# A change to a kernel

A Trainium2 kernel in Tile for eight cores. Each change is traced through the code before it is run; then its result is given, and at the end why.

## The inputs

From the reference program:

~~~python
kernel_name = 'mk_conv_preact_d2_conv_nchw96_8468e6'
~~~

The reference program's inputs, by name, type and shape, before any split over the cores:

~~~text
x: bfloat16 [4, 96, 256, 256]
L0_conv_Wq: bfloat16 [96, 96]
L0_conv_bq: bfloat16 [96]
L0_conv_Wk: bfloat16 [96, 96]
L0_conv_bk: bfloat16 [96]
L0_conv_Wv: bfloat16 [96, 96]
L0_conv_bv: bfloat16 [96]
L0_conv_Wp: bfloat16 [96, 96]
L0_conv_bp: bfloat16 [96]
L0_conv_lepe_w: bfloat16 [96, 1, 3, 3]
L0_conv_lepe_b: bfloat16 [96]
L1_conv_in_proj_w: bfloat16 [192, 96]
L1_conv_conv_w: bfloat16 [96, 1, 3, 3]
L1_conv_conv_b: bfloat16 [96]
L1_conv_x_proj_w: bfloat16 [2, 8, 96]
L1_conv_dt_proj_w: bfloat16 [2, 96, 6]
L1_conv_dt_proj_b: bfloat16 [2, 96]
L1_conv_A_logs: bfloat16 [192, 1]
L1_conv_Ds: bfloat16 [192]
L1_conv_out_norm_w: bfloat16 [96]
L1_conv_out_norm_b: bfloat16 [96]
L1_conv_out_proj_w: bfloat16 [96, 96]
L1_conv_scale_w: bfloat16 [1, 96, 1, 1]
~~~

## The kernel

This version passes the check below. Lines that stand in the diff are not repeated here, as marked.

~~~python
# ... lines 1 to 5 stand in the diff
U32 = mybir.dt.uint32
ACT = mybir.ActivationFunctionType
OP = mybir.AluOpType
AX = mybir.AxisListType
ds = bass.ds
C = 96
NB = 16
BW = 2048
# ... lines 14 to 19 stand in the diff
def _ap(t):
    return t.ap() if hasattr(t, "ap") and callable(getattr(t, "ap")) else t
def kernel(tc, ins, outs):
    nc = tc.nc
    x, out = ins["x"], outs[0]
    pid = nc.partition_id()
    par = pid % 2
    npar = 1 - par
    base = (pid // 2) * 2
    wp_cm = tc.sbuf_pool(name="wp", bufs=1)
    wp = wp_cm.__enter__()
    xf = [wp.tile([C, BW], BF, name=f"xf{i}") for i in range(NB)]
# ... lines 32 to 42 stand in the diff
    make_identity(nc, ident[:])
    Gm = wp.tile([C, C], F32, name="Gm")
    def ld(name, ap, shape):
        t = wp.tile(shape, BF, name=name)
        nc.scalar.dma_start(out=t[:], in_=ap)
        return t
    def col(name, key):
        return ld(name, ins[key].rearrange("(c o) -> c o", o=1), [C, 1])
    with tc.sbuf_pool(name="p1", bufs=4) as p1, tc.sbuf_pool(name="pst", bufs=1) as pst:
        ND = 10
        bst = pst.tile([C, ND * 4, 6], F32, name="bst")
        acc = pst.tile([C, 2, NB - ND], F32, name="acc")
        for i in range(NB):
            xin = p1.tile([C, 2, BW], BF, name="xin")
            nc.sync.dma_start(out=xin[:, 0, :], in_=x[0, :, ds(8 * i + par * (120 - 16 * i), 8), :].rearrange("c h w -> c (h w)"))
            nc.gpsimd.tensor_copy(xin[:, 1, :], xin[:, 0, ::-1])
            nc.vector.tensor_copy(xf[i][:], xin[:, ds(par, 1), :].rearrange("c o f -> c (o f)"))
            j = i - (NB - ND)
            if j >= 0:
                for k in range(4):
                    nc.vector.bn_stats(bst[:, j * 4 + k, :], xf[i][:, k * 512:(k + 1) * 512])
            else:
                jk = p1.tile([C, BW], BF, name="jk", bufs=2)
                nc.scalar.activation(jk[:], xf[i][:], ACT.Identity, accum_out=acc[:, 0, i:i + 1])
                jk = p1.tile([C, BW], BF, name="jk", bufs=2)
                nc.scalar.activation(jk[:], xf[i][:], ACT.Square, accum_out=acc[:, 1, i:i + 1])
            xv = xf[i][:].rearrange("c (r f) -> c r f", r=8)
            m1 = p1.tile([C, 4, 256], BF, name="m1", bufs=2)
            nc.vector.tensor_tensor(m1[:], xv[:, 0:4, :], xv[:, 4:8, :], OP.max)
            nc.vector.tensor_tensor(m1[:, 0:2, :], m1[:, 0:2, :], m1[:, 2:4, :], OP.max)
            nc.vector.tensor_tensor(m1[:, 0, :], m1[:, 0, :], m1[:, 1, :], OP.max)
            nc.vector.tensor_reduce(mxf[:, i * 32:(i + 1) * 32], m1[:, 0, :].rearrange("c (w k) -> c w k", k=8), AX.X, OP.max)
        mv = pst.tile([C, 2], F32, name="mv")
        nc.vector.bn_aggr(mv[:], bst[:])
        a2 = pst.tile([C, 2], F32, name="a2")
        nc.vector.tensor_reduce(a2[:], acc[:], AX.X, OP.add)
        nd = float(ND * BW)
        m2 = pst.tile([C, 1], F32, name="m2")
        nc.vector.tensor_tensor(m2[:], mv[:, 0:1], mv[:, 0:1], OP.mult)
        nc.vector.tensor_tensor(mv[:, 1:2], mv[:, 1:2], m2[:], OP.add)
        nc.vector.scalar_tensor_tensor(sums[:], mv[:], nd, a2[:], OP.mult, OP.add)
        Wq = ld("Wq", ins["L0_conv_Wq"][:, :], [C, C])
        Wk = ld("Wk", ins["L0_conv_Wk"][:, :], [C, C])
        Wv = ld("Wv", ins["L0_conv_Wv"][:, :], [C, C])
        Wp = ld("Wp", ins["L0_conv_Wp"][:, :], [C, C])
        bq, bv, bp, lb = (col(n, "L0_conv_" + n) for n in ("bq", "bv", "bp", "lepe_b"))
        tapw = wp.tile([C, 2, 2, 9], BF, name="tapw")
        nc.scalar.dma_start(out=tapw[:, 0, 0, :], in_=ins["L0_conv_lepe_w"].rearrange("c o a b -> c (o a b)"))
        nc.scalar.dma_start(out=tapw[:, 1, 0, :], in_=ins["L1_conv_conv_w"].rearrange("c o a b -> c (o a b)"))
        Win = ld("Win", ins["L1_conv_in_proj_w"].rearrange("(h o) c -> o h c", h=2), [C, 2, C])
        cb = col("cb", "L1_conv_conv_b")
        Wo = ld("Wo", ins["L1_conv_out_proj_w"][:, :], [C, C])
        onw, onb = col("onw", "L1_conv_out_norm_w"), col("onb", "L1_conv_out_norm_b")
        scw = ld("scw", ins["L1_conv_scale_w"].rearrange("a c b d -> c (a b d)"), [C, 1])
        xp6 = wp.tile([6, 2, C], BF, name="xp6")
        dtT = wp.tile([6, 2, C], BF, name="dtT")
        xpT = wp.tile([C, 2, 2], BF, name="xpT")
        dtb = wp.tile([C, 2], BF, name="dtb")
        alog = wp.tile([C, 2], BF, name="alog")
        dsk = wp.tile([C, 2], BF, name="dsk")
        for d, sel in ((0, par), (1, npar)):
            xpw = ins["L1_conv_x_proj_w"][ds(sel, 1), :, :]
            nc.scalar.dma_start(out=xp6[:, d, :], in_=xpw[:, 0:6, :].rearrange("o r c -> (o r) c"))
            nc.scalar.dma_start(out=xpT[:, d, :], in_=xpw[:, 6:8, :].rearrange("o r c -> c (o r)"))
            nc.scalar.dma_start(out=dtT[:, d, :], in_=ins["L1_conv_dt_proj_w"][ds(sel, 1), :, :].rearrange("o c r -> (o r) c"))
            nc.scalar.dma_start(out=dtb[:, d:d + 1], in_=ins["L1_conv_dt_proj_b"][ds(sel, 1), :].rearrange("o c -> c o"))
            nc.scalar.dma_start(out=alog[:, d:d + 1], in_=ins["L1_conv_A_logs"][ds(sel * C, C), :])
            nc.scalar.dma_start(out=dsk[:, d:d + 1], in_=ins["L1_conv_Ds"][ds(sel * C, C)].rearrange("(c o) -> c o", o=1))
    with tc.psum_pool(name="pw", bufs=2) as pw, tc.sbuf_pool(name="sw", bufs=1) as sw:
        def tr(name, src, scale=None):
            ps = pw.tile([C, C], BF, name="trp")
            nc.tensor.transpose(ps[:], src, ident[:C, :C])
            t = wp.tile([C, C], BF, name=name)
            nc.vector.tensor_copy(t[:], ps[:])
            return t
        def mm(name, lhsT, rhs, shape, scale=1.0, dt=BF):
            ps = pw.tile(shape, F32, name="mmp")
            nc.tensor.matmul(ps[:], lhsT, rhs, start=True, stop=True)
            t = wp.tile(shape, dt, name=name)
            nc.vector.tensor_scalar(t[:], ps[:], scale, None, OP.mult)
            return t
        Pg = sw.tile([32, 32, 3], BF, name="Pg")
        nc.vector.tensor_copy(Pg[:], ident[:32, :32].rearrange("p (a o) -> p a o", o=1).to_broadcast([32, 32, 3]))
        pgv = Pg[:].rearrange("p a b -> p (a b)")
        psg = pw.tile([C, C], F32, name="mmp")
        nc.tensor.matmul(psg[:], pgv, pgv, start=True, stop=True)
        nc.vector.tensor_scalar(Gm[:], psg[:], 1.0 / (3 * 65536.0), None, OP.mult)
        WqT, WkT, WvT = tr("WqT", Wq[:]), tr("WkT", Wk[:]), tr("WvT", Wv[:])
        sc = float(C) ** -0.5
        Mqk = mm("Mqk", WqT[:], WkT[:], [C, C], sc)
        bqk = mm("bqk", WkT[:], bq[:], [C, 1], sc, F32)
        Wvp = mm("Wvp", WvT[:], Wp[:], [C, C])
        bsum = sw.tile([C, 1], BF, name="bsum")
        nc.vector.tensor_tensor(bsum[:], bv[:], lb[:], OP.add)
        bout = mm("bout", Wp[:], bsum[:], [C, 1], 1.0, F32)
        nc.vector.tensor_tensor(bout[:], bout[:], bp[:], OP.add)
        taps = wp.tile([C, 2, 9], F32, name="taps")
        nc.vector.tensor_copy(tapw[:, :, 1, :], tapw[:, :, 0, ::-1])
        nc.vector.tensor_copy(taps[:], tapw[:, :, ds(par, 1), :].rearrange("c k o t -> c k (o t)"))
        Lt = wp.tile([C, 9, C], BF, name="Lt")
        Ct = wp.tile([C, 9, C], BF, name="Ct")
        for t in range(9):
            nc.vector.tensor_scalar(Lt[:, t, :], Wp[:], taps[:, 0, t:t + 1], None, OP.mult)
            tmp = sw.tile([C, C], BF, name="ctmp", bufs=2)
            nc.vector.tensor_scalar(tmp[:], Win[:, 0, :], taps[:, 1, t:t + 1], None, OP.mult)
            ps = pw.tile([C, C], BF, name="trp")
            nc.tensor.transpose(ps[:], tmp[:], ident[:C, :C])
            nc.vector.tensor_copy(Ct[:, t, :], ps[:])
        WzT = tr("WzT", Win[:, 1, :])
        tmp = sw.tile([C, C], BF, name="wos")
# ... lines 153 to 173 stand in the diff
        cbf = wp.tile([C, 1], F32, name="cbf")
# ... lines 175 to 183 stand in the diff
        pr = wp.tile([C, 2, 2], F32, name=f"pr{tag}")
        nc.vector.tensor_copy(pr[:], every[:, ds(base, 2), :])
        tot = wp.tile([C, 2], F32, name=f"tot{tag}")
        nc.vector.tensor_tensor(tot[:], pr[:, 0, :], pr[:, 1, :], OP.add)
        ps = psp.tile([C, 2], F32, name="gnp")
        nc.tensor.matmul(ps[:], Gm[:], tot[:], start=True, stop=True)
        me = wp.tile([C, 2], F32, name=f"me{tag}")
        nc.vector.tensor_copy(me[:], ps[:])
        v = wp.tile([C, 1], F32, name=f"v{tag}")
        nc.vector.tensor_tensor(v[:], me[:, 0:1], me[:, 0:1], OP.mult)
        nc.vector.tensor_tensor(v[:], me[:, 1:2], v[:], OP.subtract)
        nc.vector.tensor_scalar(v[:], v[:], 0.0, 1e-5, OP.max, OP.add)
        rs = wp.tile([C, 1], F32, name=f"rs{tag}")
        nc.gpsimd.tensor_tensor(rs[:], v[:], mhalf[:], OP.pow)
        nb = wp.tile([C, 1], F32, name=f"nb{tag}")
        nc.vector.scalar_tensor_tensor(nb[:], me[:, 0:1], -1.0, rs[:], OP.mult, OP.mult)
        return rs, nb
    ev1 = wp.tile([C, 8, 2], F32, name="ev1")
    with tc.collective(replica_groups=GROUP, shared_outs=[ev1[:]], sems=1) as cc:
        inc = cc.remote_dma_broadcast_einops(ev1[:], sums[:], remote_sem=cc.sems[0], repeat="R p f -> S p R f")
        cc.wait_inc(cc.sems[0], inc, acquire=[ev1[:]])
    with tc.psum_pool(name="pg1", bufs=1) as pg:
        rs1, nb1 = gn_finish("1", ev1, pg)
    l0_cm = tc.sbuf_pool(name="l0", bufs=1)
    l0 = l0_cm.__enter__()
    qt = [l0.tile([C, 32, 64], BF, name=f"q{i}") for i in range(NB)]
    dg = [[l0.tile([128, 128], BF, name=f"dg{t}_{k}") for k in range(3)] for t in range(4)]
    idx = [[[l0.tile([128, 1], U32, name=f"ix{t}_{k}_{h}") for h in range(2)] for k in range(3)] for t in range(4)]
    with tc.sbuf_pool(name="s2", bufs=1) as s2:
        dall = s2.tile([C, 8, 2, 512], BF, name="dall")
        d32 = s2.tile([C, 512], F32, name="d32")
        dsl = s2.tile([C, 2, 2, 512], BF, name="dsl")
        dn = s2.tile([C, 2, 512], BF, name="dn")
        nc.vector.tensor_scalar(d32[:], mxf[:], rs1[:], nb1[:], OP.mult, OP.add)
        nc.vector.tensor_copy(dsl[:, 0, 0, :], d32[:])
        nc.vector.tensor_tensor(dsl[:, 0, 1, :], d32[:], dsl[:, 0, 0, :], OP.subtract)
        nc.vector.tensor_copy(dsl[:, 1, :, :], dsl[:, 0, :, ::-1])
        nc.vector.tensor_copy(dn[:], dsl[:, ds(par, 1), :, :].rearrange("c o h w -> c (o h) w"))
        with tc.collective(replica_groups=GROUP, shared_outs=[dall[:], xw_all[:, :, :, :]], sems=5) as cc:
            inc = cc.remote_dma_broadcast_einops(dall[:], dn[:], remote_sem=cc.sems[0], repeat="R p h f -> S p R h f")
            cc.wait_inc(cc.sems[0], inc, acquire=[dall[:]])
            for i in range(NB):
                xr = s2.tile([C, BW], BF, name="xr", bufs=2)
                nc.sync.dma_start(out=xr[:], in_=x[0, :, 8 * i:8 * i + 8, :].rearrange("c h w -> c (h w)"))
                wt = s2.tile([C, 32, 64], BF, name="wt", bufs=2)
                nc.vector.tensor_scalar(wt[:].rearrange("c w (r k) -> c r w k", r=8), xr[:].rearrange("c (r w k) -> c r w k", r=8, k=8), rs1[:], nb1[:], OP.mult, OP.add)
                p = i // 4
                nc.sync.dma_start(out=xw_loc[p][(i % 4) * 32:(i % 4) * 32 + 32, :].rearrange("n (c p) -> c n p", c=C), in_=wt[:])
                if i % 4 == 3:
                    inc = cc.remote_dma_broadcast_einops(xw_all[p], xw_loc[p][:, :], remote_sem=cc.sems[1 + p], repeat="R n f -> S R n f")
                    cc.wait_inc(cc.sems[1 + p], inc, acquire=[xw_all[p]])
        with tc.psum_pool(name="ps2", bufs=3) as ps2:
            for t in range(4):
                S = s2.tile([128, 4096], F32, name="S", bufs=1)
                for blk in range(8):
                    pp, rh = blk // 2, blk % 2
                    ps = ps2.tile([128, 512], F32, name="sps")
                    for n, (a, b) in enumerate(((0, 0), (0, 1), (1, 0))):
                        nc.tensor.matmul(ps[:], dsl[:, 0, a, t * 128:(t + 1) * 128], dall[:, rh * 4:rh * 4 + 4, b, pp * 128:pp * 128 + 128], start=n == 0, stop=n == 2)
                    nc.scalar.activation(S[:, blk * 512:(blk + 1) * 512], ps[:], ACT.Copy)
                v8 = s2.tile([128, 8], F32, name="v8", bufs=2)
                i8 = s2.tile([128, 8], U32, name="i8", bufs=2)
                nc.vector.max(v8[:], S[:])
                nc.vector.max_index(i8[:], v8[:], S[:])
                nm = s2.tile([128, 1], F32, name="nm", bufs=2)
                nc.vector.tensor_scalar(nm[:], v8[:, 0:1], -1.0, None, OP.mult)
                w3 = s2.tile([128, 3], F32, name="w3", bufs=2)
                nc.scalar.activation(w3[:], v8[:, 0:3], ACT.Exp, bias=nm[:])
                ws = s2.tile([128, 1], F32, name="ws", bufs=2)
                nc.vector.tensor_reduce(ws[:], w3[:], AX.X, OP.add)
                nc.vector.reciprocal(ws[:], ws[:])
                nc.vector.tensor_scalar(w3[:], w3[:], ws[:], None, OP.mult)
                for k in range(3):
                    nc.vector.tensor_scalar(dg[t][k][:], ident[:], w3[:, k:k + 1], None, OP.mult)
                    for h in range(2):
                        nc.vector.tensor_scalar(idx[t][k][h][:], i8[:, k:k + 1], 2.0, float(h), OP.mult, OP.add)
        with tc.psum_pool(name="ps3", bufs=2) as ps3:
            for i in range(NB):
                xn = s2.tile([C, BW], BF, name="xn", bufs=1)
                nc.vector.tensor_scalar(xn[:], xf[i][:], rs1[:], nb1[:], OP.mult, OP.add)
                for u in range(4):
                    xu = xn[:].rearrange("c (r f) -> c r f", r=8)[:, :, u * 64:(u + 1) * 64].rearrange("c r (w k) -> c r w k", k=8)
                    L = ps3.tile([C, 8, 8, 8], F32, name="L")
                    for n, (t, a, b) in enumerate(TAPS):
                        ro, rn = max(0, -a), 8 - abs(a)
                        ko, kn = max(0, -b), 8 - abs(b)
                        nc.tensor.matmul(L[:, ro:ro + rn, :, ko:ko + kn], Lt[:, t, :], xu[:, ro + a:ro + a + rn, :, ko + b:ko + b + kn], start=n == 0, stop=n == 8)
                    Q = ps3.tile([C, 8, 64], F32, name="Q")
                    nc.tensor.matmul(Q[:].rearrange("c w (r k) -> c r w k", r=8), Mqk[:], xu, start=True, stop=True)
                    xs = xf[i][:].rearrange("c (r f) -> c r f", r=8)[:, :, u * 64:(u + 1) * 64]
                    nc.vector.scalar_tensor_tensor(xs, L[:].rearrange("c r w k -> c r (w k)"), bout[:], xs, OP.add, OP.add)
                    nc.scalar.activation(qt[i][:, u * 8:(u + 1) * 8, :], Q[:], ACT.Identity, bias=bqk[:])
    acc2 = wp.tile([C, 2, NB], F32, name="acc2")
    table = xw_all[:, :, :, :].rearrange("a r n (h f) -> (a r n h) f", h=2)
    with tc.sbuf_pool(name="s4", bufs=2) as s4, tc.psum_pool(name="ps4", bufs=1) as ps4:
        for t in range(4):
            for h in range(2):
                Gk = []
                for k in range(3):
                    g = s4.tile([128, 3072], BF, name=f"G{k}", bufs=1)
                    nc.gpsimd.indirect_dma_start(out=g[:], out_offset=None, in_=table, in_offset=bass.IndirectOffsetOnAxis(ap=idx[t][k][h][:, :1], axis=0))
                    Gk.append(g)
                cs = s4.tile([128, 3072], BF, name="cs")
                for b in range(6):
                    ps = ps4.tile([128, 512], F32, name="S", bufs=2)
                    for k in range(3):
                        nc.tensor.matmul(ps[:], dg[t][k][:], Gk[k][:, b * 512:(b + 1) * 512], start=k == 0, stop=k == 2)
                    nc.scalar.activation(cs[:, b * 512:(b + 1) * 512], ps[:], ACT.Copy)
                nc.sync.dma_start(out=ctxd[t][:, h * 3072:(h + 1) * 3072], in_=cs[:])
            for i in range(4 * t, 4 * t + 4):
                ctx = s4.tile([C, 32, 64], BF, name="ctx")
                nc.sync.dma_start(out=ctx[:], in_=ctxd[t][(i % 4) * 32:(i % 4) * 32 + 32, :].rearrange("n (c p) -> c n p", c=C))
                for h2 in range(2):
                    w0 = h2 * 16
                    S = ps4.tile([128, 8, 64], F32, name="S", bufs=2)
                    for w in range(16):
                        g, wi, pa = w // 4, (w % 4) // 2, w % 2
                        nc.tensor.matmul(S[wi * 64:wi * 64 + 64, 2 * g + pa, :], qt[i][:, w0 + w, :], ctx[:, w0 + w, :], start=True, stop=True)
                    mx = s4.tile([128, 8], F32, name="mx")
                    nc.vector.tensor_reduce(mx[:], S[:], AX.X, OP.max)
                    E = s4.tile([128, 8, 64], F32, name="E")
                    nc.vector.tensor_tensor(E[:], S[:], mx[:].rearrange("p (a o) -> p a o", o=1).to_broadcast([128, 8, 64]), OP.subtract)
                    Eb16 = s4.tile([128, 8, 64], BF, name="Eb16")
                    nc.scalar.activation(Eb16[:], E[:], ACT.Exp)
                    sm = s4.tile([128, 8], F32, name="sm")
                    nc.vector.tensor_reduce(sm[:], Eb16[:], AX.X, OP.add)
                    nc.vector.reciprocal(sm[:], sm[:])
                    at = s4.tile([128, 8, 64], BF, name="at")
                    nc.gpsimd.tensor_tensor(at[:], Eb16[:], sm[:].rearrange("p (a o) -> p a o", o=1).to_broadcast([128, 8, 64]), OP.mult)
                    aT = ps4.tile([128, 4, 128], BF, name="aT")
                    for g in range(4):
                        nc.tensor.transpose(aT[:, g, :], at[:, 2 * g:2 * g + 2, :].rearrange("p a k -> p (a k)"), ident[:])
                    aTs = s4.tile([128, 4, 128], BF, name="aTs")
                    nc.vector.tensor_copy(aTs[:], aT[:])
                    vsb = s4.tile([128, 8, C], BF, name="vsb")
                    for m4 in range(2):
                        V = ps4.tile([128, 4, C], F32, name="V", bufs=2)
                        for m in range(4):
                            mm_ = m4 * 4 + m
                            nc.tensor.matmul(V[:, m, :], ctx[:, w0 + 2 * mm_:w0 + 2 * mm_ + 2, :].rearrange("c a k -> c (a k)"), Wvp[:], start=True, stop=True)
                        nc.scalar.activation(vsb[:, m4 * 4:m4 * 4 + 4, :], V[:], ACT.Copy)
                    for pa in range(2):
                        av = ps4.tile([C, 8, 64], F32, name=f"av{pa}")
                        for m in range(8):
                            nc.tensor.matmul(av[:, m, :], vsb[pa * 64:pa * 64 + 64, m, :], aTs[pa * 64:pa * 64 + 64, m // 2, (m % 2) * 64:(m % 2) * 64 + 64], start=True, stop=True)
                        xv = xf[i][:].rearrange("c (r m two k) -> c two m r k", r=8, two=2, k=8)[:, pa, h2 * 8:h2 * 8 + 8]
                        nc.vector.tensor_tensor(xv, xv, av[:].rearrange("c m (r k) -> c m r k", r=8), OP.add)
                jk = s4.tile([C, BW], BF, name="jk2", bufs=1)
                nc.scalar.activation(jk[:], xf[i][:], ACT.Identity, accum_out=acc2[:, 0, i:i + 1])
                jk = s4.tile([C, BW], BF, name="jk2", bufs=1)
                nc.scalar.activation(jk[:], xf[i][:], ACT.Square, accum_out=acc2[:, 1, i:i + 1])
    l0_cm.__exit__(None, None, None)
    sums2 = wp.tile([C, 2], F32, name="sums2")
    nc.vector.tensor_reduce(sums2[:], acc2[:], AX.X, OP.add)
    ev2 = wp.tile([C, 8, 2], F32, name="ev2")
    l1_cm = tc.sbuf_pool(name="l1", bufs=1)
    l1 = l1_cm.__enter__()
    hal = l1.tile([C, 8, 256], BF, name="hal")
    with tc.collective(replica_groups=GROUP, shared_outs=[ev2[:], hal[:]], sems=2) as cc:
        inc = cc.remote_dma_broadcast_einops(ev2[:], sums2[:], remote_sem=cc.sems[0], repeat="R p f -> S p R f")
        inc2 = cc.remote_dma_broadcast_einops(hal[:], xf[NB - 1][:, 7 * 256:], remote_sem=cc.sems[1], repeat="R p f -> S p R f")
        cc.wait_inc(cc.sems[0], inc, acquire=[ev2[:]])
        cc.wait_inc(cc.sems[1], inc2, acquire=[hal[:]])
    with tc.psum_pool(name="pg2", bufs=1) as pg:
        rs2, nb2 = gn_finish("2", ev2, pg)
    hrow = l1.tile([C, 256], BF, name="hrow")
# ... lines 350 to 492 stand in the diff
~~~

## The check

Each version is built for the chip and then run in the instruction-level simulator with its race detector on. The run must end, and the outputs must be finite and agree with the reference within bounds. A version can fail by a data race, a semaphore race, a deadlock, NaN or inf, wrong values, a read of memory that it has not written, or a refusal by the build. The simulator fills memory that was never written with NaN and refuses most reads of bytes that still belong to an earlier tile. Tile gives a tile its slot at its first write; tiles of one tag take their slots in the order in which the code first writes them, while other ready work may be reordered; a deadlock over slots is found when the kernel is built.

## Change 1, to the kernel above

~~~diff
--- before.py
+++ after.py
@@ -1,5 +1,6 @@
 import concourse.bass as bass
 from concourse import mybir
+from concourse.libnrt import ArmIdentity, get_dma_mask_from_physical
 from concourse.masks import make_identity
 BF = mybir.dt.bfloat16
 F32 = mybir.dt.float32
@@ -14,6 +15,7 @@
 NS = 8
 SW = 4096
 GROUP = [list(range(8))]
+PHYS = {ArmIdentity(k, n=128).logical: k for k in range(128)}
 TAPS = [(4, 0, 0)] + [(3 * (a + 1) + (b + 1), a, b) for a in (-1, 0, 1) for b in (-1, 0, 1) if (a, b) != (0, 0)]
 def input_shard_spec():
     return {"x": (("core_a", "core_b"), None, "hbm", None)}
@@ -32,11 +34,12 @@
     xw_loc = [nc.dram_tensor(f"xw_loc{p}", [128, 6144], BF) for p in range(4)]
     xw_all = nc.dram_tensor("xw_all", [4, 8, 128, 6144], BF)
     ctxd = [nc.dram_tensor(f"ctxd{t}", [128, 6144], BF) for t in range(4)]
-    bcd = [nc.dram_tensor(f"bcd{s}", [32, 512], BF) for s in range(NS)]
-    t0d = [nc.dram_tensor(f"t0d{s}", [C, SW], BF) for s in range(NS)]
-    ud = [nc.dram_tensor(f"ud{s}", [C, SW], BF) for s in range(NS)]
-    od = [nc.dram_tensor(f"od{s}", [C, SW], BF) for s in range(NS)]
-    oall = [nc.dram_tensor(f"oall{s}", [8, C, SW], BF) for s in range(NS)]
+    bcd = [nc.dram_tensor(f"bcd{i}", [16, 512], BF) for i in range(NB)]
+    szd = [nc.dram_tensor(f"szd{i}", [C, BW], BF) for i in range(NB)]
+    dld = [nc.dram_tensor(f"dld{i}", [C, BW], BF) for i in range(NB)]
+    dbd = [nc.dram_tensor(f"dbd{i}", [C, BW], BF) for i in range(NB)]
+    ydd = [nc.dram_tensor(f"ydd{i}", [C, BW], BF) for i in range(6)]
+    oall = [nc.dram_tensor(f"oall{i}", [8, C, BW], BF) for i in range(NB)]
     sums = wp.tile([C, 2], F32, name="sums")
     mxf = wp.tile([C, 512], BF, name="mxf")
     ident = wp.tile([128, 128], BF, name="ident")
@@ -153,21 +156,19 @@
         nc.vector.tensor_scalar(tmp[:], Wo[:], scw[:], None, OP.mult)
         WoT = tr("WoT", tmp[:])
         Wd = [mm(f"Wd{d}", xp6[:, d, :], dtT[:, d, :], [C, C]) for d in range(2)]
-        LBC = wp.tile([C, 8 * 32], BF, name="LBC")
+        LBC = wp.tile([C, 4 * 16], BF, name="LBC")
         nc.vector.memset(LBC[:], 0.0)
         for q in range(4):
-            nc.vector.tensor_copy(LBC[:, q * 8:q * 8 + 33 * 7 + 1:33], xpT[:, q // 2, q % 2:q % 2 + 1].to_broadcast([C, 8]))
+            nc.vector.tensor_copy(LBC[:, q * 4:q * 4 + 17 * 3 + 1:17], xpT[:, q // 2, q % 2:q % 2 + 1].to_broadcast([C, 4]))
         C96 = wp.tile([C, C], BF, name="C96")
         nc.vector.tensor_scalar(C96[:], ident[:C, :C], 96.0, -1.0, OP.mult, OP.add)
         dsum = wp.tile([C, 1], F32, name="dsum")
         nc.vector.tensor_tensor(dsum[:], dsk[:, 0:1], dsk[:, 1:2], OP.add)
-        CD = wp.tile([C, C], BF, name="CD")
-        nc.vector.tensor_scalar(CD[:], C96[:], dsum[:], None, OP.mult)
-        Ev = wp.tile([C, 8 * 8], BF, name="Ev")
+        Ev = wp.tile([C, 16], BF, name="Ev")
         nc.vector.memset(Ev[:], 0.0)
-        nc.vector.memset(Ev[:, 0:64:9], 1.0)
-        Eb = wp.tile([8, 8, C], BF, name="Eb")
-        nc.vector.tensor_copy(Eb[:], ident[:8, :8].rearrange("p (a o) -> p a o", o=1).to_broadcast([8, 8, C]))
+        nc.vector.memset(Ev[:, 0:16:5], 1.0)
+        Eb = wp.tile([4, 4, C], BF, name="Eb")
+        nc.vector.tensor_copy(Eb[:], ident[:4, :4].rearrange("p (a o) -> p a o", o=1).to_broadcast([4, 4, C]))
         negA = wp.tile([C, 2], F32, name="negA")
         nc.scalar.activation(negA[:], alog[:], ACT.Exp)
         nc.vector.tensor_scalar(negA[:], negA[:], -1.0, None, OP.mult)
@@ -175,9 +176,13 @@
         nc.vector.tensor_copy(cbf[:], cb[:])
         dtbf = wp.tile([C, 2], F32, name="dtbf")
         nc.vector.tensor_copy(dtbf[:], dtb[:])
-        onwf = wp.tile([C, 2], F32, name="onwf")
+        onwf = sw.tile([C, 2], F32, name="onwf")
         nc.vector.tensor_copy(onwf[:, 0:1], onw[:])
         nc.vector.tensor_copy(onwf[:, 1:2], onb[:])
+        WoTw = wp.tile([C, C], BF, name="WoTw")
+        nc.vector.tensor_scalar(WoTw[:], WoT[:], onwf[:, 0:1], None, OP.mult)
+        WoTb = wp.tile([C, C], BF, name="WoTb")
+        nc.vector.tensor_scalar(WoTb[:], WoT[:], onwf[:, 1:2], None, OP.mult)
     mhalf = wp.tile([C, 1], F32, name="mhalf")
     nc.vector.memset(mhalf[:], -0.5)
     def gn_finish(tag, every, psp):
@@ -350,143 +355,211 @@
     nc.vector.tensor_copy(hrow[:], hal[:, ds(base + npar, 1), ::-1].rearrange("c o f -> c (o f)"))
     def norm2(o, i):
         nc.vector.tensor_scalar(o, i, rs2[:], nb2[:], OP.mult, OP.add)
+    NRES = 10
+    yd = [l1.tile([C, BW], BF, name=f"yd{i}") for i in range(NRES)]
     hfin = wp.tile([C, 1], F32, name="hfin")
-    hprev = None
     with tc.sbuf_pool(name="a1", bufs=2) as a1, tc.psum_pool(name="pa1", bufs=2) as pa1:
-        for s in range(NS):
-            xn = a1.tile([C, 18, 258], BF, name="xn2")
-            nc.gpsimd.memset(xn[:, :, 0:258:257], 0.0)
-            for e in range(2):
-                norm2(xn[:, 1 + 8 * e:9 + 8 * e, 1:257], xf[2 * s + e][:].rearrange("c (r f) -> c r f", r=8))
-            if s == 0:
-                nc.gpsimd.memset(xn[:, 0, :], 0.0)
-            else:
-                norm2(xn[:, 0, 1:257], xf[2 * s - 1][:, 7 * 256:])
-            norm2(xn[:, 17, 1:257], xf[2 * s + 2][:, 0:256] if s < NS - 1 else hrow[:])
-            u = a1.tile([C, SW], BF, name="u")
-            for b in range(4):
-                U = pa1.tile([C, 1024], F32, name="U")
+        xnt = [a1.tile([C, 10, 258], BF, name=f"xnt{k}", bufs=1) for k in range(2)]
+        for k in range(2):
+            nc.gpsimd.memset(xnt[k][:], 0.0)
+        us = {}
+        bcs_ = {}
+        hp = [None]
+        def stage_a(i):
+            xn = xnt[i % 2]
+            norm2(xn[:, 1:9, 1:257], xf[i][:].rearrange("c (r f) -> c r f", r=8))
+            if i > 0:
+                norm2(xn[:, 0, 1:257], xf[i - 1][:, 7 * 256:])
+            norm2(xn[:, 9, 1:257], xf[i + 1][:, 0:256] if i < NB - 1 else hrow[:])
+            u = a1.tile([C, BW], BF, name="u", bufs=4)
+            us[i] = u
+            for b in range(2):
+                U = pa1.tile([C, 1024], F32, name="U", bufs=3)
                 for hf in range(2):
                     r0 = 4 * b + 2 * hf
                     for n, (t, a, bb) in enumerate(TAPS):
                         nc.tensor.matmul(U[:, hf * 512:hf * 512 + 512].rearrange("c (r f) -> c r f", r=2), Ct[:, t, :], xn[:, r0 + 1 + a:r0 + 3 + a, 1 + bb:257 + bb], start=n == 0, stop=n == 8)
                 nc.scalar.activation(u[:, b * 1024:(b + 1) * 1024], U[:], ACT.Silu, bias=cbf[:])
-            bcp = pa1.tile([32, 512], F32, name="bcp", bufs=1)
-            for j in range(8):
-                nc.tensor.matmul(bcp[:], LBC[:, j * 32:(j + 1) * 32], u[:, j * 512:(j + 1) * 512], start=j == 0, stop=j == 7)
-            bcs = a1.tile([32, 512], BF, name="bcs")
+            for b in range(2):
+                Z = pa1.tile([C, 1024], F32, name="U", bufs=3)
+                for hf in range(2):
+                    r0 = 4 * b + 2 * hf
+                    nc.tensor.matmul(Z[:, hf * 512:hf * 512 + 512].rearrange("c (r f) -> c r f", r=2), WzT[:], xn[:, r0 + 1:r0 + 3, 1:257], start=True, stop=True)
+                sz = a1.tile([C, 1024], BF, name="sz")
+                nc.scalar.activation(sz[:], Z[:], ACT.Silu)
+                nc.sync.dma_start(out=szd[i][:, b * 1024:(b + 1) * 1024], in_=sz[:])
+            bcp = pa1.tile([16, 512], F32, name="D")
+            for j in range(4):
+                nc.tensor.matmul(bcp[:], LBC[:, j * 16:(j + 1) * 16], u[:, j * 512:(j + 1) * 512], start=j == 0, stop=j == 3)
+            bcs = a1.tile([16, 512], BF, name="bcs")
             nc.vector.tensor_copy(bcs[:], bcp[:])
-            nc.sync.dma_start(out=bcd[s][:, :], in_=bcs[:])
-            nc.sync.dma_start(out=ud[s][:, :], in_=u[:])
-            Bb = a1.tile([C, SW], BF, name="Bb")
-            Cb = a1.tile([C, SW], BF, name="Cb")
-            for q, tl in ((0, Bb), (1, Cb)):
-                nc.sync.dma_start(out=tl[:], in_=bcd[s][q * 8:q * 8 + 8, :].rearrange("(o j) n -> o (j n)", o=1).to_broadcast([C, SW]))
-            dl = a1.tile([C, SW], BF, name="dl")
-            dA = a1.tile([C, SW], F32, name="dA", bufs=1)
-            for b in range(4):
-                D = pa1.tile([C, 1024], F32, name="D", bufs=1)
-                for hf in range(2):
-                    o = b * 1024 + hf * 512
-                    nc.tensor.matmul(D[:, hf * 512:hf * 512 + 512], Wd[0][:], u[:, o:o + 512], start=True, stop=True)
-                nc.scalar.activation(dl[:, b * 1024:(b + 1) * 1024], D[:], ACT.Softplus, bias=dtbf[:, 0:1])
-            for b in range(2):
-                nc.scalar.activation(dA[:, b * 2048:(b + 1) * 2048], dl[:, b * 2048:(b + 1) * 2048], ACT.Exp, scale=negA[:, 0:1])
-            nc.gpsimd.tensor_tensor(dl[:], dl[:], u[:], OP.mult)
-            nc.vector.tensor_tensor(dl[:], dl[:], Bb[:], OP.mult)
-            h = a1.tile([C, SW], BF, name="h")
-            nc.vector.tensor_tensor_scan(h[:], dA[:], dl[:], 0.0 if s == 0 else hprev[:, SW - 1:SW], OP.mult, OP.add)
-            hprev = h
-            t0 = dl
-            nc.vector.tensor_tensor(t0[:], h[:], Cb[:], OP.mult)
-            nc.sync.dma_start(out=t0d[s][:, :], in_=t0[:])
-        nc.vector.tensor_copy(hfin[:], hprev[:, SW - 1:SW])
+            nc.sync.dma_start(out=bcd[i][:, :], in_=bcs[:])
+        def stage_b(i0):
+            P = [(i, b) for i in (i0, i0 + 1) for b in range(2)]
+            dl = {}
+            e1 = {}
+            for i, b in P:
+                u = us[i]
+                for d in range(2):
+                    t = a1.tile([C, 1024], BF, name=f"dl{d}", bufs=5 if d == 0 else 2)
+                    dl[i, b, d] = t
+                    for hf in range(2):
+                        o = b * 1024 + hf * 512
+                        D = pa1.tile([C, 512], F32, name="D")
+                        nc.tensor.matmul(D[:], Wd[d][:], u[:, o:o + 512], start=True, stop=True)
+                        nc.scalar.activation(t[:, hf * 512:hf * 512 + 512], D[:], ACT.Softplus, bias=dtbf[:, d:d + 1])
+                us_ = u[:, b * 1024:(b + 1) * 1024]
+                e0 = a1.tile([C, 1024], BF, name="e0", bufs=4)
+                nc.gpsimd.tensor_tensor(e0[:], dl[i, b, 0][:], us_, OP.mult)
+                f1 = a1.tile([C, 1024], BF, name="e1", bufs=3)
+                nc.gpsimd.tensor_tensor(f1[:], dl[i, b, 1][:], us_, OP.mult)
+                nc.sync.dma_start(out=dld[i][:, b * 1024:(b + 1) * 1024], in_=dl[i, b, 1][:])
+                dl[i, b, 2] = e0
+                e1[i, b] = f1
+            for i, b in P:
+                sl = slice(b * 1024, (b + 1) * 1024)
+                bt = []
+                for q in range(3):
+                    t = a1.tile([C, 1024], BF, name=f"bc{q}", bufs=2)
+                    nc.sync.dma_start(out=t[:], in_=bcd[i][q * 4 + 2 * b:q * 4 + 2 * b + 2, :].rearrange("(o j) n -> o (j n)", o=1).to_broadcast([C, 1024]))
+                    bt.append(t)
+                dA = a1.tile([C, 1024], F32, name="dA")
+                nc.scalar.activation(dA[:], dl[i, b, 0][:], ACT.Exp, scale=negA[:, 0:1])
+                e0 = dl[i, b, 2]
+                nc.vector.tensor_tensor(e0[:], e0[:], bt[0][:], OP.mult)
+                h = a1.tile([C, 1024], BF, name="h")
+                nc.vector.tensor_tensor_scan(h[:], dA[:], e0[:], 0.0 if hp[0] is None else hp[0][:, 1023:1024], OP.mult, OP.add)
+                hp[0] = h
+                if i < NRES:
+                    y, ysl = yd[i], sl
+                else:
+                    y, ysl = a1.tile([C, 1024], BF, name="ysp"), slice(0, 1024)
+                nc.gpsimd.tensor_scalar(y[:, ysl], us[i][:, sl], dsum[:], None, OP.mult)
+                t0 = bt[1]
+                nc.vector.tensor_tensor(t0[:], h[:], bt[1][:], OP.mult)
+                nc.vector.tensor_tensor(y[:, ysl], y[:, ysl], t0[:], OP.add)
+                if i >= NRES:
+                    nc.sync.dma_start(out=ydd[i - NRES][:, sl], in_=y[:, ysl])
+                f1 = e1[i, b]
+                nc.vector.tensor_tensor(f1[:], f1[:], bt[2][:], OP.mult)
+                nc.sync.dma_start(out=dbd[i][:, sl], in_=f1[:])
+        for s in range(NS + 1):
+            if s < NS:
+                stage_a(2 * s)
+                stage_a(2 * s + 1)
+            if s > 0:
+                stage_b(2 * s - 2)
+        nc.vector.tensor_copy(hfin[:], hp[0][:, 1023:1024])
     hev = wp.tile([C, 8, 1], F32, name="hev")
     with tc.collective(replica_groups=GROUP, shared_outs=[hev[:]], sems=1) as cc:
         inc = cc.remote_dma_broadcast_einops(hev[:], hfin[:], remote_sem=cc.sems[0], repeat="R p f -> S p R f")
         cc.wait_inc(cc.sems[0], inc, acquire=[hev[:]])
-    hin = wp.tile([C, 1], F32, name="hin")
-    nc.vector.tensor_copy(hin[:], hev[:, ds(base + npar, 1), :].rearrange("c o f -> c (o f)"))
-    with tc.sbuf_pool(name="b1", bufs=2) as b1, tc.psum_pool(name="pb1", bufs=1) as pb1, tc.collective(
-        replica_groups=GROUP, shared_outs=[o[:, :, :] for o in oall], sems=NS
+    hin0 = wp.tile([C, 1], F32, name="hin0")
+    nc.vector.tensor_copy(hin0[:], hev[:, ds(base + npar, 1), :].rearrange("c o f -> c (o f)"))
+    with tc.sbuf_pool(name="b1", bufs=2) as b1, tc.psum_pool(name="pb1", bufs=2) as pb1, tc.collective(
+        replica_groups=GROUP, shared_outs=[o[:, :, :] for o in oall], sems=NB
     ) as cc:
-        eps8 = b1.tile([8, 1], F32, name="eps8", bufs=1)
-        nc.vector.memset(eps8[:], 1e-5)
-        for s in reversed(range(NS)):
-            u = b1.tile([C, SW], BF, name="u", bufs=1)
-            nc.sync.dma_start(out=u[:], in_=ud[s][:, :])
-            t0 = b1.tile([C, SW], BF, name="t0", bufs=1)
-            nc.sync.dma_start(out=t0[:], in_=t0d[s][:, :])
-            Bb = b1.tile([C, SW], BF, name="Bb", bufs=1)
-            Cb = b1.tile([C, SW], BF, name="Cb", bufs=1)
-            for q, tl in ((2, Bb), (3, Cb)):
-                nc.sync.dma_start(out=tl[:], in_=bcd[s][q * 8:q * 8 + 8, :].rearrange("(o j) n -> o (j n)", o=1).to_broadcast([C, SW]))
-            sz = b1.tile([C, SW], BF, name="sz", bufs=1)
-            for e in range(2):
-                xn = b1.tile([C, BW], BF, name="xn2", bufs=1)
-                norm2(xn[:], xf[2 * s + e][:])
-                for b in range(2):
-                    Z = pb1.tile([C, 1024], F32, name="Z")
-                    for hf in range(2):
-                        o = b * 1024 + hf * 512
-                        nc.tensor.matmul(Z[:, hf * 512:hf * 512 + 512], WzT[:], xn[:, o:o + 512], start=True, stop=True)
-                    nc.scalar.activation(sz[:, e * 2048 + b * 1024:e * 2048 + (b + 1) * 1024], Z[:], ACT.Silu)
-            dl = b1.tile([C, SW], BF, name="dl")
-            dA = b1.tile([C, SW], F32, name="dA", bufs=1)
-            for b in range(4):
-                D = pb1.tile([C, 1024], F32, name="Z")
-                for hf in range(2):
-                    o = b * 1024 + hf * 512
-                    nc.tensor.matmul(D[:, hf * 512:hf * 512 + 512], Wd[1][:], u[:, o:o + 512], start=True, stop=True)
-                nc.scalar.activation(dl[:, b * 1024:(b + 1) * 1024], D[:], ACT.Softplus, bias=dtbf[:, 1:2])
-            nc.scalar.preload_act_table_set("natural_log_exp_and_others")
-            for b in range(2):
-                nc.scalar.activation(dA[:, b * 2048:(b + 1) * 2048], dl[:, b * 2048:(b + 1) * 2048], ACT.Exp, scale=negA[:, 1:2])
-            nc.gpsimd.tensor_tensor(dl[:], dl[:], u[:], OP.mult)
-            nc.vector.tensor_tensor(dl[:], dl[:], Bb[:], OP.mult)
-            h = b1.tile([C, SW], BF, name="h", bufs=1)
-            nc.vector.tensor_tensor_scan(h[:, ::-1], dA[:, ::-1], dl[:, ::-1], hin[:], OP.mult, OP.add)
-            hin = b1.tile([C, 1], F32, name="hin")
-            nc.vector.tensor_copy(hin[:], h[:, 0:1])
-            t1 = dl
-            nc.vector.tensor_tensor(t1[:], h[:], Cb[:], OP.mult)
-            yc = b1.tile([C, SW], BF, name="yc", bufs=1)
-            var = pb1.tile([8, 512], F32, name="var")
-            for b in range(4):
-                Y = pb1.tile([C, 1024], F32, name="Y")
-                for hf in range(2):
-                    o = b * 1024 + hf * 512
-                    for n, (wt_, src) in enumerate(((CD, u), (C96, t0), (C96, t1))):
-                        nc.tensor.matmul(Y[:, hf * 512:hf * 512 + 512], wt_[:], src[:, o:o + 512], start=n == 0, stop=n == 2)
-                nc.scalar.activation(yc[:, b * 1024:(b + 1) * 1024], Y[:], ACT.Copy, scale=1.0 / C)
-                sq = b1.tile([C, 1024], BF, name="sq")
-                nc.scalar.activation(sq[:], yc[:, b * 1024:(b + 1) * 1024], ACT.Square)
+        nc.scalar.preload_act_table_set("natural_log_exp_and_others")
+        eps4 = b1.tile([4, 1], F32, name="eps4", bufs=1)
+        nc.vector.memset(eps4[:], 1e-5)
+        L, T1, YC, RR = {}, {}, {}, {}
+        hb = [hin0, 0]
+        def load(i):
+            d = b1.tile([C, BW], BF, name="dl")
+            nc.scalar.dma_start(out=d[:], in_=dld[i][:, :])
+            e = b1.tile([C, BW], BF, name="db")
+            nc.scalar.dma_start(out=e[:], in_=dbd[i][:, :])
+            z = b1.tile([C, BW], BF, name="sz", bufs=4)
+            nc.scalar.dma_start(out=z[:], in_=szd[i][:, :])
+            c = b1.tile([4, 512], BF, name="c1r")
+            nc.scalar.dma_start(out=c[:], in_=bcd[i][12:16, :])
+            if i < NRES:
+                y = yd[i]
+            else:
+                y = b1.tile([C, BW], BF, name="yl")
+                nc.scalar.dma_start(out=y[:], in_=ydd[i - NRES][:, :])
+            L[i] = (d, e, z, c, y)
+        def scan(i):
+            d, e, z, c, y = L[i]
+            for b in (1, 0):
+                sl = slice(b * 1024, (b + 1) * 1024)
+                dA = b1.tile([C, 1024], F32, name="dA")
+                nc.scalar.activation(dA[:], d[:, sl], ACT.Exp, scale=negA[:, 1:2])
+                h = b1.tile([C, 1024], BF, name="h", bufs=5)
+                nc.vector.tensor_tensor_scan(h[:, ::-1], dA[:, ::-1], e[:, sl][:, ::-1], hb[0][:, 0:1], OP.mult, OP.add)
+                hn = b1.tile([C, 1], F32, name="hn")
+                nc.vector.tensor_copy(hn[:], h[:, 0:1])
+                hb[0] = hn
                 for hf in range(2):
                     j = 2 * b + hf
-                    nc.tensor.matmul(var[:], Ev[:, j * 8:j * 8 + 8], sq[:, hf * 512:(hf + 1) * 512], start=j == 0, stop=j == 7)
-            vs = b1.tile([8, 512], F32, name="vs")
-            nc.scalar.activation(vs[:], var[:], ACT.Ln, scale=1.0 / C, bias=eps8[:])
-            rr = b1.tile([8, 512], BF, name="rr")
+                    Cp = pb1.tile([C, 512], F32, name="Cp")
+                    nc.tensor.matmul(Cp[:], Eb[:4, j, :], c[:], start=True, stop=True)
+                    nc.vector.tensor_tensor(h[:, hf * 512:hf * 512 + 512], h[:, hf * 512:hf * 512 + 512], Cp[:], OP.mult)
+                T1[i, b] = h
+        def center(i):
+            y = L[i][4]
+            yc = b1.tile([C, BW], BF, name="yc")
+            YC[i] = yc
+            var = pb1.tile([4, 512], F32, name="var", bufs=1)
+            for j in range(4):
+                b, hf = j // 2, j % 2
+                sl = slice(j * 512, (j + 1) * 512)
+                Y = pb1.tile([C, 512], F32, name="Y")
+                nc.tensor.matmul(Y[:], C96[:], y[:, sl], start=True, stop=False)
+                nc.tensor.matmul(Y[:], C96[:], T1[i, b][:, hf * 512:hf * 512 + 512], start=False, stop=True)
+                nc.scalar.activation(yc[:, sl], Y[:], ACT.Copy, scale=1.0 / C)
+                sq = b1.tile([C, 512], BF, name="sq")
+                nc.gpsimd.tensor_tensor(sq[:], yc[:, sl], yc[:, sl], OP.mult)
+                nc.tensor.matmul(var[:], Ev[:, j * 4:j * 4 + 4], sq[:], start=j == 0, stop=j == 3)
+            vs = b1.tile([4, 512], F32, name="vs")
+            nc.scalar.activation(vs[:], var[:], ACT.Ln, scale=1.0 / C, bias=eps4[:])
+            rr = b1.tile([4, 512], BF, name="rr")
             nc.scalar.activation(rr[:], vs[:], ACT.Exp, scale=-0.5)
-            for j in range(8):
-                R = pb1.tile([C, 512], F32, name="R")
-                nc.tensor.matmul(R[:], Eb[:, j, :], rr[:], start=True, stop=True)
+            RR[i] = rr
+        def project(i):
+            yc, z = YC[i], L[i][2]
+            nc.vector.tensor_tensor(yc[:], yc[:], z[:], OP.mult)
+            oo = b1.tile([C, 2, BW], BF, name="oo", bufs=3)
+            for j in range(4):
                 sl = slice(j * 512, (j + 1) * 512)
+                R = pb1.tile([C, 512], F32, name="R", bufs=1)
+                nc.tensor.matmul(R[:], Eb[:4, j, :], RR[i][:], start=True, stop=True)
                 nc.vector.tensor_tensor(yc[:, sl], yc[:, sl], R[:], OP.mult)
-            nc.vector.tensor_scalar(yc[:], yc[:], onwf[:, 0:1], onwf[:, 1:2], OP.mult, OP.add)
-            nc.vector.tensor_tensor(yc[:], yc[:], sz[:], OP.mult)
-            oo = b1.tile([C, 2, SW], BF, name="oo", bufs=1)
-            for j in range(8):
-                Op = pb1.tile([C, 512], F32, name="O", bufs=2)
-                nc.tensor.matmul(Op[:], WoT[:], yc[:, j * 512:(j + 1) * 512], start=True, stop=True)
-                nc.vector.tensor_tensor(oo[:, 0, j * 512:(j + 1) * 512], Op[:], xf[2 * s + j // 4][:, (j % 4) * 512:(j % 4) * 512 + 512], OP.add)
-            nc.vector.tensor_copy(oo[:, 1, :], oo[:, 0, ::-1])
-            nc.sync.dma_start(out=od[s][:, :], in_=oo[:, ds(par, 1), :].rearrange("c o f -> c (o f)"))
-            inc = cc.remote_dma_broadcast_einops(oall[s][:, :, :], od[s][:, :], remote_sem=cc.sems[s], repeat="R c f -> S R c f")
-            cc.wait_inc(cc.sems[s], inc, acquire=[oall[s][:, :, :]])
-            for R_ in range(8):
-                b_, hf = R_ // 2, R_ % 2
-                r0 = hf * 128 + 16 * (s if hf == 0 else NS - 1 - s)
-                nc.sync.dma_start(out=out[b_, :, r0:r0 + 16, :].rearrange("c h w -> c (h w)"), in_=oall[s][R_])
+                O = pb1.tile([C, 512], F32, name="O")
+                nc.tensor.matmul(O[:], ident[:C, :C], xf[i][:, sl], start=True, stop=False)
+                nc.tensor.matmul(O[:], WoTb[:], z[:, sl], start=False, stop=False)
+                nc.tensor.matmul(O[:], WoTw[:], yc[:, sl], start=False, stop=True)
+                nc.scalar.activation(oo[:, 0, sl], O[:], ACT.Copy)
+            nc.gpsimd.tensor_copy(oo[:, 1, :], oo[:, 0, ::-1])
+            nc.sync.dma_start(out=out[0, :, 8 * i:8 * i + 8, :].rearrange("c h w -> c (h w)"), in_=oo[:, 0, :])
+            for arm in tc.SwitchCoreId([mybir.EngineType.Pool], n=128):
+                r = arm.logical % 8
+                root = PHYS[arm.logical - r]
+                if r:
+                    to = ArmIdentity(root, n=128).pa
+                    cc.remote_dma(oall[i][r], oo[:, r % 2, :], remote_sem=cc.sems[i], pid=to.pnc, routing_id=to.rid, dma_engine_mask=get_dma_mask_from_physical(int(arm), root))
+                else:
+                    if i == NB - 1:
+                        cc.wait_entry_barrier(synchronizes=[oall[i][:, :, :]])
+                    n = sum(bin(get_dma_mask_from_physical(PHYS[arm.logical + q], root)).count("1") for q in range(1, 8))
+                    cc.wait_inc(cc.sems[i], n, acquire=[oall[i][:, :, :]])
+        def store(i):
+            with tc.If(pid == 0):
+                for R_ in range(1, 8):
+                    b_, hf = R_ // 2, R_ % 2
+                    r0 = 8 * i if hf == 0 else 128 + 8 * (NB - 1 - i)
+                    nc.sync.dma_start(out=out[b_, :, r0:r0 + 8, :].rearrange("c h w -> c (h w)"), in_=oall[i][R_])
+        load(NB - 1)
+        for k in range(NB + 3):
+            if k + 1 < NB:
+                load(NB - 1 - (k + 1))
+            if k < NB:
+                scan(NB - 1 - k)
+            if 0 <= k - 1 < NB:
+                center(NB - 1 - (k - 1))
+            if 0 <= k - 2 < NB:
+                project(NB - 1 - (k - 2))
+            if 0 <= k - 3 < NB:
+                store(NB - 1 - (k - 3))
     l1_cm.__exit__(None, None, None)
     wp_cm.__exit__(None, None, None)
~~~

### Trace

1. Hunks in order.
   - Imports, `PHYS`: core-identity tables.
   - DRAM: `bcd/szd/dld/dbd/oall` per 8-row block (16), `ydd` (6).
   - Weights: `LBC` 64 columns, `Ev` 16, `Eb` [4,4,C], `CD` gone, `WoTw/WoTb` new, `onwf` moved to `sw`.
   - Pass a1: `stage_a/stage_b`, PSUM tags `U` (3) and `D` (2), resident `yd[0..9]`.
   - Pass b1: `load/scan/center/project/store`, PSUM tags `Cp, var, Y, R, O`, 16 semaphores, sends to one root core.

2. Index algebra. `LBC[:, q*4:q*4+52:17]` names q*4, +17, +34, +51. For q=3 these are 12, 29, 46, 63, inside 64. Block j then feeds PSUM row q*4+j. Rows for (q=1, b=1) are 6:8, two 512-wide chunks, matching a [C,1024] tile. `bcd[i][12:16]` is q=3, the reverse C. `Ev[:, 0:16:5]` hits 0, 5, 10, 15, which is column j of each 4-wide block. `Eb[:4, j, :]` selects row j with K=4. These agree.

3. PSUM. a1: `U` is 4 KiB, two banks, times 3 = 6; `D` is one bank times 2 (`bcp` shares the tag); 8 in all. b1: Cp 2 + var 1 + Y 2 + R 1 + O 2 = 8. Earlier PSUM pools are closed by their `with`. Each matmul output is at most 512 fp32 within one bank. `O` runs start, middle, stop in its own bank. `var` opens once at j==0 and closes at j==3. No bank holds two open groups.

4. Convolution border. `xnt[k]` is zeroed once. Block 0 uses `xnt[0]` and leaves row 0 at zero; block 2 onward overwrites row 0 from `xf[i - 1]`. Columns 0 and 257 are never written again. Block 15 takes row 9 from `hrow`. `xf` is not changed in a1. Every byte read has a writer.

5. Slots in a1. `u` has four: at s=1, blocks 2, 3 are made while 0, 1 serve `stage_b(0)`; block 4 waits for block 0's last reader. `dl0` needs 4 of 5, `e0` 4 of 4. `e1` has 3 slots, yet four `f1` are written before the second loop reads the first. Does the fourth hang? It waits for `nc.sync.dma_start(out=dbd[i][:, sl], in_=f1[:])` of the first pair. That needs `bt[2]` and the first `f1`, neither of which uses the fourth `f1`. Other ready work may pass the waiting Pool instruction, so no cycle forms.

6. Scan chain. `h` has 2 slots; scan k reads column 1023 of h(k-1) and reuses h(k-2), whose readers (scan k-1 and the C product) are done by then. The first trip uses 0.0, and the last feeds `hfin`. In b1, `hn` saves `h[:, 0:1]` before `h` is multiplied by `Cp`, so the carry is the state. Both passes carry across blocks in the right direction: b = (1, 0), blocks 15 down to 0.

7. Slots in b1. Iteration k loads k+1, scans k, centres k-1, projects k-2. `sz` needs 4 of 4. `h` needs two per block over two blocks, 4 of 5. `yc` and `rr` need 2. `yl` has 2 slots for three live blocks while i >= 10: the load for k+1 waits for `center` of k-1. That centre stands later in the same stretch, before the switch and the `If`, and does not use the new load. Ready work can go first; no cycle.

8. Space, padded to 32 bytes per partition. wp: 65536 for `xf` plus 12064 of small tiles = 77600. l1: 4096 + 512 + 40960 = 45568. a1: 10368 + 16384 + 4096 + 2048 + 10240 + 4096 + 8192 + 6144 + 12288 + 8192 + 4096 + 4096 = 90240. Sum 213408. b1: 8192+8192+16384+2048+8192+8192+10240+64+8192+2048+4096+2048+24576+32 = 102496, sum 225664. The Trainium skill puts usable SBUF at about 208 KiB, 212992. If every slot ever declared counts at once, both passes exceed it.

9. Step 8 counts slots whose tiles are dead. A tile takes its slot at first write and is released after its last accessor. When b1 runs, `Lt, Ct` (3456), `hal, hrow` (4608), `mxf` (1024), `Gm` (384) and the remaining dead weights and statistics (about 5470) have no reader left: about 14940. That leaves about 210720, under 212992. In a1 the dead `Lt` (1728) and phase-0 weights bring 213408 below the limit too. Whether released bytes of an open pool may serve another pool is not printed, so this stays the largest doubt.

10. Arithmetic. Old output was Wo((n·w + b)·z). New `WoTw` and `WoTb` scale WoT's input partitions by w and b, applied to n·z and to z: the same sum. `ident` adds the residual. `y` holds dsum·u + C·h, and `center` adds the reverse part through `C96`, linear in both. `rr = exp(-0.5 ln(var/C + eps))` is as before.

11. Engine rules. Pool's new operands (`e0, f1, y, sq, oo`) are all SBUF. `h` times `Cp` and `yc` times `R` each have one PSUM input. ACT reads PSUM `O` and writes SBUF.

12. Exchange. Core r sends `oo[:, r % 2, :]` into `oall[i][r]` at the root; r%2 equals `par`, so flips match. Each block has its own `cc.sems[i]`, so no increment can meet another block's wait. The root waits for n, summed over seven senders' masks, with `acquire=[oall[i]...]`, before `store` reads rows 1..7. `store` places hf=1 at 128 + 8*(15-i), the mirror of the load. Rows 0 to 127 of `out[0]` come from the root's own `oo`. Other cores write only `out[0]`; full output now exists on core 0 alone, which the printed lines treat as deliberate.

13. Weighing. Tag waits, PSUM, indices and algebra close. The riskiest new access is the remote write into `oall[i][r]`, closed by `cc.wait_inc(cc.sems[i], n, acquire=[oall[i][:, :, :]])`. The remaining threat is a build refusal for SBUF space, which arises if dead tiles still occupy their bytes. The forecast is a pass, with that refusal second.

Verdict before the run: it passes the check (chance of passing: 60 in 100).

### Result

The version was refused by the build.

~~~text
ValueError: Not enough space for pool "a1" with 88.125 kb per partition, max_allocated=0 in MemoryType.SB. There was 87.5625 kb per partition left
Pool allocated at kernel.py:400
~~~

## Trying a fix

Step 8 found this: "a1" with 88.125 kb is its 90240 bytes, against 87.5625 kb (89664) left. `NRES = 10` set it off. Step 8's 102496 for "b1" would miss by 12832, so here `l1` is shrunk by four `yd` tiles, 16384 bytes, with ten `ydd` buffers replacing six.

~~~diff
--- before.py
+++ after.py
@@ -39,5 +39,5 @@
     dld = [nc.dram_tensor(f"dld{i}", [C, BW], BF) for i in range(NB)]
     dbd = [nc.dram_tensor(f"dbd{i}", [C, BW], BF) for i in range(NB)]
-    ydd = [nc.dram_tensor(f"ydd{i}", [C, BW], BF) for i in range(6)]
+    ydd = [nc.dram_tensor(f"ydd{i}", [C, BW], BF) for i in range(10)]
     oall = [nc.dram_tensor(f"oall{i}", [8, C, BW], BF) for i in range(NB)]
     sums = wp.tile([C, 2], F32, name="sums")
@@ -356,5 +356,5 @@
     def norm2(o, i):
         nc.vector.tensor_scalar(o, i, rs2[:], nb2[:], OP.mult, OP.add)
-    NRES = 10
+    NRES = 6
     yd = [l1.tile([C, BW], BF, name=f"yd{i}") for i in range(NRES)]
     hfin = wp.tile([C, 1], F32, name="hfin")
~~~

With six resident `yd` tiles, 106048 bytes are left for either pass, above 90240 for `a1` and 102496 for `b1`. Blocks 6 to 15 use `ydd[0]` to `ydd[9]`, through the existing `ysp` and `yl` paths. More blocks now rely on the two `yl` slots, whose waits step 7 found acyclic. A fault in the exchange or in slot order, hidden so far by the refusal, is the main remaining risk. Chance of passing: 72 in 100.

The patched version was refused by the build.

~~~text
(TensorCopy: I-4593)Source Kernel "test_kernel:timed_kernel"File "kernel.py",line 355 [INTERNAL_ERROR] [NCC_IBIR243] Access pattern out of bounds. Pattern: [[2048,96],[-1,256]] - Please open a support ticket at https:/issues/new. You may also be able to obtain more information using the 'XLA_IR_DEBUG' and 'XLA_HLO_DEBUG' environment variables.
~~~

### A second try, on top of the first

The first fault is gone: no pool is refused, and an access pattern that it hid now shows. Line 355 opens the diff's last hunk: `nc.vector.tensor_copy(hrow[:], hal[:, ds(base + npar, 1), ::-1]...)`. `hal` holds 8 * 256 = 2048 elements per partition, and the reversed read is 256 elements at step -1, exactly `[[2048,96],[-1,256]]`. Its true start, (base + npar) * 256 + 255, lies inside `hal`, but it depends on the core. Likely the whole start sits in a register and the verifier counts down from 0, to -255. The change leaves this line as it was; likely its `SwitchCoreId` or `If` altered how the start is lowered. A repair can keep run-time selection and reversal in separate instructions, as `xin` and `dsl` already do. The other `ds` reads printed step forward.

~~~diff
--- before.py
+++ after.py
@@ -353,5 +353,7 @@
         rs2, nb2 = gn_finish("2", ev2, pg)
     hrow = l1.tile([C, 256], BF, name="hrow")
-    nc.vector.tensor_copy(hrow[:], hal[:, ds(base + npar, 1), ::-1].rearrange("c o f -> c (o f)"))
+    hsel = l1.tile([C, 256], BF, name="hsel")
+    nc.vector.tensor_copy(hsel[:], hal[:, ds(base + npar, 1), :].rearrange("c o f -> c (o f)"))
+    nc.vector.tensor_copy(hrow[:], hsel[:, ::-1])
     def norm2(o, i):
         nc.vector.tensor_scalar(o, i, rs2[:], nb2[:], OP.mult, OP.add)
~~~

The run-time read now steps forward, [1, 256] from its start, and the reversed read starts at the fixed element 255 of `hsel`, so neither leaves its tensor under the verifier's count. The values in `hrow` are unchanged. `hsel` adds 512 bytes to `l1`, leaving 105536 for `b1`, which needs 102496. The cause of the refusal in an unchanged line rests on a likely reading, and the new exchange with core 0 has still not run. Chance of passing: 62 in 100.

The patched version passed the check.

The run confirms that both passes fit and that the split copy builds; the patched version was not run on a chip. It cures both refusals for the check; among the waits it adds is that of the copy into `hrow` after the one into `hsel`. The second patch moves the same elements as before and only gives the verifier a form that it accepts. Four resident `yd` tiles are given up for spills through `ydd`. Naming `SwitchCoreId` or `If` in try 2 was a guess about lowering; no run tested the `hsel` patch without the smaller `NRES`. That the start sits in a register and is counted from 0 is likewise a guess.

## Why change 1 failed

Two rules decide. The first comes from the space message: a pool needs the whole size of its tags, times their `bufs`, beside the pools still open. In the kernel before the change `l1` held no `yd`, and that left its larger `a1` (118976 bytes by the same count) room.

The second comes from the verifier's message: the pattern it checks must stay inside the tensor. The elements that `hrow` takes do lie in `hal`: base + npar is at most 7, so the read starts at most at 2047 and steps down within that row. The refusal therefore does not show a wrong index. It strikes one form, a run-time start with a negative step. Splitting it leaves a forward run-time read and a reversal at a fixed start.

The kernel before the change passes with that form, so the form alone does not bring the refusal. What tipped the verifier is left open.

On a chip. The build refuses this version, so no program exists and nothing reaches a chip.

The trace in hindsight. Step 9 went wrong. Step 8 had the sums; step 9 then subtracted "about 14940" of dead tiles such as `Lt` and `hal`, assuming unchecked that bytes freed inside an open pool serve another pool. A slot at first write concerns tiles of one pool and tag. The printed code shows both pools still open: `wp_cm.__exit__(None, None, None)` and `l1_cm.__exit__(None, None, None)` are the last lines. With that, step 8 already gives a refusal.

Step 8's count for `wp` and `l1` (123168) leaves 89824 bytes, 160 more than the message does. The printed lines do not explain them, and they change nothing.

Step 4 follows `hrow` only as the writer of row 9. It could not foresee the second refusal from that unchanged line, and the runs do not say what brought it out.

Step 12's "root waits" is loose: `cc.wait_inc` only declares the count, and the later reads of `oall[i]` in `store` wait. Step 13 named the space refusal as the remaining threat but ranked it second. The slot counts in steps 5 and 7 hold for the patched version, where the `yl` case now runs down to block 6.

To carry over. When a change adds resident tiles to a pool that stays open, sum every tag times `bufs` of all open pools at each later pool's opening, and subtract nothing for tiles that have no reader left.
